# A change to a kernel

A Trainium2 kernel in Tile. Each change is traced through the code before it is run; then its result is given, and at the end why.

## The inputs

From the reference program:

~~~python
kernel_name = 'mk_gnn_resnorm_d4_gnn_r32_a3ec62'
~~~

The reference program's inputs, by name, type and shape:

~~~text
x: float32 [3125, 128]
src: int32 [100000]
dst: int32 [100000]
edge_attr_3: float32 [100000, 3]
edge_type_500: int32 [100000]
edge_type_8: int32 [100000]
node_type_4: int32 [3125]
L0_gnn_z: float32 [500, 64]
L0_gnn_Wc_w: float32 [192, 128]
L0_gnn_P_w: float32 [320, 128]
L0_gnn_y_w: float32 [128, 8]
L0_gnn_residual_weight: float32 [1]
L1_gnn_W1: float32 [128, 128]
L1_gnn_b1: float32 [128]
L1_gnn_W2: float32 [128, 128]
L1_gnn_b2: float32 [128]
L2_gnn_Wq: float32 [128, 128]
L2_gnn_Wk: float32 [128, 128]
L2_gnn_Wv: float32 [128, 128]
L2_gnn_We: float32 [3, 4]
L2_gnn_Wo: float32 [128, 128]
L2_gnn_bo: float32 [128]
L2_gnn_Wm: float32 [256, 128]
L2_gnn_bm: float32 [128]
L3_gnn_W_Q: float32 [4, 128, 128]
L3_gnn_W_K: float32 [4, 128, 128]
L3_gnn_W_V: float32 [4, 128, 128]
L3_gnn_W_edge: float32 [8, 128, 128]
L3_gnn_mu: float32 [8]
~~~

## The kernel

This version passes the check below. Parts that the changes do not touch are left out, as marked.

~~~python
from contextlib import ExitStack
import concourse.bass as bass
import concourse.tile as tile
from concourse import mybir
from concourse.masks import make_identity
from concourse._compat import with_exitstack
F32 = mybir.dt.float32
F16 = mybir.dt.float16
BF16 = mybir.dt.bfloat16
I32 = mybir.dt.int32
AF = mybir.ActivationFunctionType
OP = mybir.AluOpType
AX = mybir.AxisListType
PSUM = bass.MemoryType.PSUM
DRAM = bass.MemoryType.DRAM
P = 128
N = 3125
NT = 25
NP = NT * P
E = 100000
# ... lines 21 to 24 left out
W = 8
D = 128
# ... lines 27 to 29 left out
NET = 8
H = 8
R = 64
HC = 2 * D + H
# ... lines 34 to 36 left out
CAP = [57, 42, 40, 39, 38, 37, 36, 35, 35, 34, 33, 33, 32, 31, 31, 30, 30, 29, 28, 28, 27, 26, 25, 24, 21]
assert len(CAP) == NT
OFF = [sum(CAP[:t]) for t in range(NT + 1)]
NS = OFF[NT]
PW = 6
ETAIL = 128
# ... lines 43 to 51 left out
def chunks(t):
    return [(s, min(W, CAP[t] - s)) for s in range(0, CAP[t], W)]
def segments(t):
    cs = chunks(t)
    n = -(-len(cs) // 3)
    runs = [cs[i * len(cs) // n:(i + 1) * len(cs) // n] for i in range(n)]
    return [(run[0][0], sum(run[-1]), run) for run in runs]
def runs(t):
    n = (3 * CAP[t] + 2 * W) // (4 * W)
    k, part = CAP[t] // W, CAP[t] % W
    rest = [part] * (part > 0) + [W] * (k - n)
    k = n + len(rest)
    cs, s = [], 0
    for i in range(k):
        mult = (i + 1) * n // k > i * n // k
        w = W if mult else rest.pop(0)
        cs.append((s, w, mult))
        s += w
    m = -(-k // 3)
    return [cs[i * k // m:(i + 1) * k // m] for i in range(m)]
@with_exitstack
def tile_gnn(ctx, tc, a, out):
    nc = tc.nc
    V, A, G, T = nc.vector, nc.scalar, nc.gpsimd, nc.tensor
    const = ctx.enter_context(tc.tile_pool(name="const", bufs=1))
    dram = ctx.enter_context(tc.tile_pool(name="dram", bufs=1, space=DRAM))
    late = ctx.enter_context(tc.tile_pool(name="late", bufs=1))
    early = ExitStack()
    slots = early.enter_context(tc.tile_pool(name="slots", bufs=1))
# ... lines 81 to 104 left out
    before = const.tile([P, SUP * P], BF16, name="before")
# ... lines 106 to 209 left out
    def edge_table(key, unsorted, payload, between):
        table = dram.tile([E + ETAIL, PW], I32, name="edge_table")
        keep = const.tile([P, NT, 4], F32, name="order_sb_d")
        with tc.tile_pool(name="key_d", bufs=1) as kp, tc.tile_pool(name="kw_d", bufs=3) as kw, \
                tc.tile_pool(name="kps_d", bufs=1, space=PSUM) as ps:
# ... lines 215 to 231 left out
            run = kp.tile([P, NT + 1, P], BF16, name="run")
# ... lines 233 to 241 left out
            total = kp.tile([P, P], F32, name="total")
# ... lines 243 to 251 left out
                at = kw.tile([P, 4, P], F32, name="at")
# ... lines 253 to 278 left out
            for t in range(NT):
                put = kw.tile([P, NT, 4], F32, name="put")
# ... lines 281 to 284 left out
            with tc.If(unsorted > 0):
# ... lines 286 to 288 left out
                def put(c, pos):
                    unordered("edge_table", scatter(table, pos, payload[:, c, :], bounds_check=E - 1,
                                                    oob_is_err=False), "places differ")
# ... lines 292 to 310 left out
    V.tensor_scalar(yw8, yw, 0.8, None, op0=OP.mult)
    zq = slots.tile([P, NK, 4 * R], BF16, name="zq")
    G.memset(zq[:, :, 3 * R:], 0.0)
    def tables(tp, ps):
        yw2 = tp.tile([P, H], F32, name="yw2", bufs=1)
        V.tensor_scalar(yw2, yw, 0.2, None, op0=OP.mult)
# ... lines 317 to 325 left out
        def table(src, n, width, w, dst, parts=None):
            for r in range(0, dst.shape[0], P):
                k = min(P, n - r)
                xt = tp.tile([P, width], F32, name=f"xt{width}")
                if k < P:
                    G.memset(xt, 0.0)
                nc.sync.dma_start(xt[:k], src[r:r + k])
                xps = ps.tile([P, P], F32, name="xps", tag="ohT_ps")
                T.transpose(xps[:width], xt, ident)
                xT = tp.tile([P, P], F32, name="xT")
                A.activation(xT[:width], xps[:width], AF.Copy)
                hps = ps.tile([P, HC], F32, name="hps", tag="look", bufs=2)
                T.matmul(hps, xT[:width], w, start=True, stop=True)
                h = tp.tile([P, HC + R], F32, name="h")
                A.activation(h[:, :HC], hps, AF.Copy)
                if parts is not None:
                    V.tensor_copy(h[:, HC:], xt)
                    rest = tp.tile([P, R], F32, name="rest")
                    for i in range(3):
                        p = parts[:, r // P, i * R:(i + 1) * R]
                        V.tensor_copy(p, xt if i == 0 else rest)
                        if i < 2:
                            V.tensor_sub(rest, xt if i == 0 else rest, p)
                nc.sync.dma_start(dst[r:r + P], h[:, :dst.shape[1]])
        table(a["L0_gnn_z"], NREL, R, zw[:R], z_tab, zq)
        table(a["x"], N, D, w0[:, D:D + HC], h_tab)
    with tc.tile_pool(name="edges", bufs=1) as ep:
# ... lines 353 to 388 left out
        with tc.tile_pool(name="fallp", bufs=1, space=PSUM) as ps:
# ... lines 390 to 411 left out
    od = Order("d", order_d)
# ... lines 413 to 418 left out
    with tc.tile_pool(name="overp", bufs=1, space=PSUM) as ps:
# ... lines 420 to 423 left out
        V.tensor_scalar(rounds, rounds0, 3, None, op0=OP.arith_shift_right)
# ... lines 425 to 431 left out
    with tc.tile_pool(name="srcp", bufs=1) as sp, tc.tile_pool(name="srcq", bufs=2, space=PSUM) as ps:
# ... lines 433 to 442 left out
            live = sp.tile([P, max(CAP)], F32, name="live", bufs=2)
# ... lines 444 to 449 left out
        V.tensor_scalar(rel, rel, float(PADREL), None, op0=OP.add)
        V.tensor_scalar(srcs, srcs, float(NP), None, op0=OP.add)
        digit = sp.tile([P, NS], I32, name="digit")
        V.tensor_scalar(digit, srcs, 127, None, op0=OP.bitwise_and)
        V.tensor_scalar(srclo, digit, 1.0, None, op0=OP.add)
        V.tensor_scalar(digit, srcs, 7, None, op0=OP.arith_shift_right)
# ... lines 456 to 479 left out
    def count_up(pool, ps):
        up = ps.tile([P, P, 2], BF16, name="c_up")
        of = up.rearrange("p d s -> p (d s)")
        ri = pool.tile([P, 1], I32, name="c_ri")
        V.tensor_copy(ri, rowid)
        V.tensor_scalar(ri, ri, 1, None, op0=OP.arith_shift_right)
# ... lines 486 to 492 left out
    def one_hots(to, nums, n, up, of=P):
# ... lines 494 to 498 left out
    def counts(t, cp, ps, up):
# ... lines 500 to 508 left out
        V.tensor_tensor_scan(inc, oh, oh, 0.0, op0=OP.add, op1=OP.max)
# ... lines 510 to 535 left out
        for s0 in range(0, n, SG):
# ... lines 537 to 549 left out
            for s in range(k):
                T.matmul(perm, ohb[:, s // 2, :, s % 2], oha[:, s // 2, :, :, s % 2], start=(s0 + s == 0),
                         stop=(s0 + s == n - 1))
        ends = cp.tile([P, 2, NAX + NAX % 2], BF16, name="c_ends")
        V.tensor_scalar(ends[:, 0, :NA], perm[:, :NA], -1.0, None, op0=OP.add)
        A.activation(ends[:, 1, :NA], perm[:, NA:], AF.Copy)
        cs = cp.tile([P, NP], BF16, name="c_sb")
        for c in range(NCW):
# ... lines 558 to 572 left out
            A.activation(cs[:, c * CW:c * CW + w], cps[:, :w], AF.Copy)
# ... lines 574 to 582 left out
    def behind(pool, body):
        cur = pool.tile([P, NT], F32, name="cur", bufs=1)
        V.tensor_add(cur, od.start, caps)
        left = pool.tile([P, NT], F32, name="left", bufs=1)
        V.tensor_sub(left, od.deg, caps)
        trips = nc.values_load(rounds, min_val=0, max_val=E)
        with tc.For_i(0, trips, 1):
            live = pool.tile([P, NT], F32, name="live")
            V.tensor_scalar(live, left, 0.0, None, op0=OP.is_gt)
# ... lines 592 to 595 left out
            for t in range(NT):
# ... lines 597 to 599 left out
                V.tensor_scalar(mk, slotid[:, :W], left[:, t:t + 1], NEG, op0=OP.is_ge, op1=OP.mult)
                on = pool.tile([P, W], F32, name="on")
                V.tensor_scalar(on, slotid[:, :W], left[:, t:t + 1], None, op0=OP.is_lt)
                rl = pool.tile([P, W], I32, name="rl")
                V.scalar_tensor_tensor(rl, pl[:, :, 1], float(-PADREL), on, op0=OP.add, op1=OP.mult)
                V.tensor_scalar(rl, rl, float(PADREL), None, op0=OP.add)
                body(t, pl, mk, rl)
            V.tensor_scalar(cur, cur, float(W), None, op0=OP.add)
            V.tensor_scalar(left, left, float(-W), None, op0=OP.add)
    def softmax(pool, lg, n, heads, m, l, ex=None):
        corr, rest = weights(pool, lg, n, heads, m, l, ex)
        rest()
        return corr
    def weights(pool, lg, n, heads, m, l, ex=None):
        ex = lg if ex is None else ex
        mx = pool.tile([P, heads], F32, name="mx")
        V.tensor_reduce(mx, lg.rearrange("p s h -> p h s"), AX.X, OP.max)
        mn = pool.tile([P, heads], F32, name="mn")
        V.tensor_max(mn, m, mx)
        corr = pool.tile([P, heads], F32, name="corr")
        V.tensor_sub(corr, m, mn)
        V.tensor_sub(lg, lg, mn.unsqueeze(1).to_broadcast([P, n, heads]))
        A.activation(ex, lg, AF.Exp)
        A.activation(corr, corr, AF.Exp)
        def rest():
            V.tensor_copy(m, mn)
            sm = pool.tile([P, heads], F32, name="sm")
            V.tensor_reduce(sm, ex.rearrange("p s h -> p h s"), AX.X, OP.add)
            V.tensor_mul(l, l, corr)
            V.tensor_add(l, l, sm)
        return corr, rest
    def faded(acc, corr, heads):
        acch = acc.rearrange("p (h d) -> p h d", h=heads)
        V.tensor_mul(acch, acch, corr.unsqueeze(2).to_broadcast([P, heads, D // heads]))
    def transposed(pool, ps, x, name, tag="tp"):
# ... lines 635 to 637 left out
        A.activation(xT, tp, AF.Copy)
        return xT
    def layernorm(pool, dst, y, t):
# ... lines 641 to 646 left out
        A.activation(sd, sd, AF.Sqrt)
# ... lines 648 to 656 left out
    def put(table, o, t, rows):
        unordered(f"rows_{table.name}", scatter(table, o.ids(t), rows), "nodes differ")
    x1_tab = dram.tile([NP, D], F32, name="x1_tab")
    xq_tab = dram.tile([NP, 2 * D], F32, name="xq_tab")
    kv_tab = dram.tile([NP, 2 * D], F32, name="kv_tab")
    ktv_tab = dram.tile([NP, NET * 2 * D], F32, name="ktv_tab")
    u_tab = dram.tile([P, NT * 3 * D], BF16, name="u_tab")
    sums_tab = dram.tile([NP, D + R], F32, name="sums_tab")
    with tc.tile_pool(name="l0", bufs=2) as wp, tc.tile_pool(name="l0s", bufs=1) as sp, \
            tc.tile_pool(name="l0p", bufs=2, space=PSUM) as ps, tc.tile_pool(name="l0q", bufs=1, space=PSUM) as ps1, \
# ... lines 667 to 673 left out
        gates = sp.tile([1, 2 * sum(len(run) for t in range(NT) for run in runs(t))], F32, name="gates")
# ... lines 675 to 677 left out
        nc.sync.dma_start(sums_tab.rearrange("(t p) d -> p t d", p=P),
                          nosum.unsqueeze(1).to_broadcast([P, NT, D + R]))
# ... lines 680 to 683 left out
        def own(t):
            x = wp.tile([P, D], F32, name="x", bufs=3)
            G.memset(x, 0.0)
            gather(x, a["x"], od.ids(t), bounds_check=N - 1, oob_is_err=False)
            return x
        def prologue(t, x):
# ... lines 690 to 693 left out
            A.activation(hw, pw, AF.Copy)
            hq = wp.tile([P, 3, D], BF16, name="hq")
            A.activation(hq[:, 0, :], pw[:, :D], AF.Copy)
            hrest = wp.tile([P, D], F32, name="hrest")
            V.tensor_sub(hrest, pw[:, :D], hq[:, 0, :])
            A.activation(hq[:, 1, :], hrest, AF.Copy)
            V.tensor_sub(hq[:, 2, :], hrest, hq[:, 1, :])
            return hw, hq
        def argument(hq, k):
            pre = ps.tile([P, 4, P], F32, name="pre")
            for i in range(3):
                T.matmul(pre[:, :k], hq[:, i, :], identb.unsqueeze(1).to_broadcast([P, k, P]), start=(i == 0),
                         stop=False)
            return pre
        def logits(pre, k, lg_ps, g=None):
            low = wp.tile([P, 4, P], F32, name="low")
            A.activation(low[:, :k], pre[:, :k], AF.Relu)
            if g is not None:
                A.activation(gates[:1, g:g + 1], low[:1, 0, :1], AF.Copy)
            for s in range(k):
                T.matmul(lg_ps[:, s, :], low[:, s, :], yw8, start=True, stop=True)
        def halved(v, n, last=None):
            while n > 2:
# ... lines 717 to 719 left out
            if n == 2:
                V.tensor_add(v[:, 0] if last is None else last, v[:, 0], v[:, 1])
        def held(rows, g):
            if g is not None and g >= LEAD:
                G.tensor_copy(rows[:1, :, 0], gates[:1, g - LEAD:g - LEAD + 1].to_broadcast([1, rows.shape[1]]))
        def gathered(hq, idx, rl, n, za, lg_ps, g=None):
            hs = wp.tile([P, W, HC], F32, name="hs", bufs=8)
            zs = wp.tile([P, W, HC + R], F32, name="zs")
            for s in range(n):
                if s % 4 == 0:
                    held(hs[:, s:min(s + 4, n)], None if g is None else g + s // 4)
                gather(hs[:, s, :], h_tab, idx(s))
                gather(zs[:, s, :], z_tab, rl[:, s:s + 1])
            V.tensor_add(hs[:, :n], hs[:, :n], zs[:, :n, :HC])
            halved(zs[:, :, HC:], n)
            V.tensor_add(za, za, zs[:, 0, HC:])
            for s0 in range(0, n, 4):
                k = min(4, n - s0)
                pre = argument(hq, k)
                for s in range(k):
                    T.matmul(pre[:, s, :], hs[:, s0 + s, :D], ident, start=False, stop=(s == k - 1))
                logits(pre, k, lg_ps[:, s0:s0 + k], None if g is None else g + s0 // 4)
# ... lines 742 to 749 stand in the diff
                              .to_broadcast([P, n * P]))
            ohs = []
            for i in range(NK):
                oh = wp.tile([P, W * P], BF16, name="oh", bufs=NK + 2)
                V.tensor_scalar(oh[:, :n * P], rb[:, :n * P], relid[:, i:i + 1], None, op0=OP.is_equal)
                ohs.append(oh)
            zT = wp.tile([P, W * P], F32, name="zT")
            for s0 in range(0, n, 4):
                k = min(4, n - s0)
                cols = slice(s0 * P, (s0 + k) * P)
# ... lines 760 to 764 left out
                A.activation(zT[:, cols], zps, AF.Copy)
                pre = argument(hq, k)
                T.matmul(pre[:, :k], zw[:, :D], zT[:, cols], start=False, stop=False)
                for s in range(k):
                    T.matmul(pre[:, s, :], hs[:, s0 + s, :D], ident, start=False, stop=(s == k - 1))
                logits(pre, k, lg_ps[:, s0:s0 + k], g + s0 // 4)
            for s0 in range(0, n, 3):
                k = min(3, n - s0)
                t_ps = ps1.tile([P, 3, HC - D], F32, name="t_ps")
                for s in range(k):
                    T.matmul(t_ps[:, s, :], zT[:, (s0 + s) * P:(s0 + s + 1) * P], zw[:, D:], start=True, stop=True)
                V.tensor_add(hs[:, s0:s0 + k, D:], hs[:, s0:s0 + k, D:], t_ps[:, :k])
            assert n == W
# ... lines 778 to 780 left out
            halved(zh, W // 2, zbT if first else None)
            if not first:
                V.tensor_add(zbT, zbT, zh[:, 0])
            return hs
        def masked(lg_ps, hss, n, mk):
            lg = wp.tile([P, max(CAP), H], F32, name="lgs")
            for s0, w, hs in hss:
                V.tensor_add(lg[:, s0:s0 + w], lg_ps[:, s0:s0 + w], hs[:, :w, 2 * D:])
            V.tensor_add(lg[:, :n], lg[:, :n], mk.unsqueeze(2).to_broadcast([P, n, H]))
            return lg
        def spread(ac, hs, ex, n):
            val = hs[:, :n, D:2 * D]
            valh = val.rearrange("p s (h d) -> p s h d", h=H)
            V.tensor_tensor(valh, valh, ex.unsqueeze(3).to_broadcast([P, n, H, D // H]), op=OP.mult)
            halved(hs[:, :, D:2 * D], n)
            V.tensor_add(ac, ac, hs[:, 0, D:2 * D])
        def behind0(t, pl, mk, rl):
            _, hq = prologue(t, own(t))
            ac, za, az = sums_of(t)
            lg_ps = ps1.tile([P, max(CAP), H], F32, name="lg")
            hs = gathered(hq, lambda s: pl[:, s, 0:1], rl, W, za, lg_ps)
            lg = masked(lg_ps, [(0, W, hs)], W, mk)
            corr = softmax(wp, lg[:, :W], W, H, m[:, t, :], l[:, t, :])
            faded(ac, corr, H)
            spread(ac, hs, lg[:, :W], W)
# ... lines 806 to 808 left out
        def all_counts():
            for t in range(NT):
                yield from counts(t, cp, ps1, up)
        steps = all_counts()
        n_steps = sum(4 + -(-CAP[t] // SG) + NCW for t in range(NT))
        done = 0.0
        def close(t, x, hw, ac, za, zbT):
# ... lines 816 to 818 left out
            A.activation(zaT, zaT_ps[:R], AF.Copy)
# ... lines 820 to 823 left out
            V.tensor_scalar(zb, zb_ps, od.rdeg[:, t:t + 1], None, op0=OP.mult)
# ... lines 825 to 837 left out
            A.activation(mf[:, 1:, :], mf[:, 1:, :], AF.Exp)
            V.tensor_mul(l[:, t, :], l[:, t, :], mf[:, 2, :])
            V.tensor_add(l[:, t, :], l[:, t, :], mf[:, 1, :])
            rl = wp.tile([P, H], F32, name="rcl")
            V.reciprocal(rl, l[:, t, :])
            V.tensor_mul(mf[:, 1:, :], mf[:, 1:, :], rl.unsqueeze(1).to_broadcast([P, 2, H]))
            def heads(ap):
                return ap.rearrange("p (h d) -> p h d", h=H)
            ts = self_[:, D:]
            V.tensor_mul(heads(ac), heads(ac), mf[:, 2, :].unsqueeze(2).to_broadcast([P, H, D // H]))
            V.tensor_mul(heads(ts), heads(ts), mf[:, 1, :].unsqueeze(2).to_broadcast([P, H, D // H]))
            V.tensor_add(ac, ac, ts)
            V.scalar_tensor_tensor(ac, x, rw, ac, op0=OP.mult, op1=OP.add)
            V.scalar_tensor_tensor(ac, ac, 0.2, ac, op0=OP.mult, op1=OP.max)
            has = wp.tile([P, 2], F32, name="has")
            V.tensor_scalar(has[:, 0:1], od.deg[:, t:t + 1], 0.0, None, op0=OP.is_gt)
            V.tensor_scalar(has[:, 1:2], od.deg[:, t:t + 1], 0.0, 1.0, op0=OP.is_le, op1=OP.add)
# ... lines 855 to 863 stand in the diff
            u3 = wp.tile([P, 3, D], BF16, name="u3")
            A.activation(u3[:, 0, :], u_ps, AF.Copy)
            rest = wp.tile([P, D], F32, name="rest")
            V.tensor_sub(rest, u_ps, u3[:, 0, :])
            V.tensor_copy(u3[:, 1, :], rest)
            V.tensor_sub(u3[:, 2, :], rest, u3[:, 1, :])
# ... lines 870 to 876 stand in the diff
                owed.pop(0)()
# ... lines 878 to 894 stand in the diff
                        unset = False
                    else:
# ... lines 897 to 902 stand in the diff
                    while done > 0:
                        next(steps, None)
                        done -= 1
                s0, s1 = run[0][0], sum(run[-1][:2])
                with tc.high_priority(offset=AHEAD):
                    lg = masked(lg_ps[:, s0:s1], hss, s1 - s0, mask[:, OFF[t] + s0:OFF[t] + s1])
                    corr, rest = weights(wp, lg[:, :s1 - s0], s1 - s0, H, m[:, t, :], l[:, t, :])
                    faded(ac, corr, H)
                    rest()
                for q, w, hs in hss:
# ... lines 913 to 918 stand in the diff
    bias = mid.tile([P, NS, H2], F32, name="bias")
    idx3 = mid.tile([P, NS], I32, name="idx3")
    we = row_of(mid, a["L2_gnn_We"].rearrange("k h -> (k h)"), 3 * H2, "we")
    with ExitStack() as ctx1, tc.tile_pool(name="l1", bufs=2) as wp, tc.tile_pool(name="l1s", bufs=1) as sp:
        u1 = sp.tile([P, NT, 3, D], BF16, name="u1")
        nc.sync.dma_start(u1, u_tab.rearrange("p (t k d) -> p t k d", t=NT, k=3))
        more = sp.tile([P, 1], F32, name="more")
        V.tensor_reduce(more, crowd, AX.X, OP.max)
        V.tensor_scalar(more, more, 0.0, None, op0=OP.is_gt)
# ... lines 928 to 930 left out
        V.tensor_add(generali, more[0:1, :], roundf)
        general = nc.values_load(generali, min_val=0, max_val=E)
        rows = sp.tile([1, 1], I32, name="rows")
        sums = sp.tile([P, NP], F32, name="sums")
        G.memset(sums, 0.0)
        with tc.If(general > 0):
            with tc.tile_pool(name="l1g", bufs=1) as gp, tc.tile_pool(name="l1gp", bufs=1, space=PSUM) as ps:
# ... lines 938 to 942 left out
                V.tensor_reduce(mostd, od.deg, AX.X, OP.max)
                T.transpose(mostp, mostd.to_broadcast([P, P]), ident)
                mosti = gp.tile([1, 1], I32, name="mosti")
                V.tensor_reduce(mosti, mostp[0:1, :], AX.X, OP.max)
                V.tensor_scalar(mosti, mosti, float(W - 1), None, op0=OP.add)
                V.tensor_scalar(rows, mosti, 3, None, op0=OP.arith_shift_right)
                trips = nc.values_load(rows, min_val=0, max_val=E)
                yg = [ps.tile([P, CW], F32, name=f"yg{c}") for c in range(NCW)]
                for t in range(NT):
# ... lines 952 to 954 left out
                    V.tensor_copy(cur, od.start[:, t:t + 1])
                    left = gp.tile([P, 1], F32, name="left")
                    V.tensor_copy(left, od.deg[:, t:t + 1])
                    with tc.For_i(0, trips, 1):
                        live = gp.tile([P, 1], F32, name="live1")
                        V.tensor_scalar(live, left, 0.0, None, op0=OP.is_gt)
# ... lines 961 to 966 left out
                        on = gp.tile([P, W], F32, name="on")
                        V.tensor_scalar(on, slotid[:, :W], left, None, op0=OP.is_lt)
                        at = gp.tile([P, W], F32, name="at")
# ... lines 970 to 974 left out
                        V.tensor_scalar(left, left, float(-W), None, op0=OP.add)
# ... lines 976 to 989 left out
        ps1 = ctx1.enter_context(tc.tile_pool(name="l1p", bufs=1, space=PSUM))
# ... lines 991 to 995 left out
        for i, k in enumerate("qkv"):
            nc.sync.dma_start(wqkv2[:, i * D:(i + 1) * D], a[f"L2_gnn_W{k}"])
        deg1 = sp.tile([P, NT], F32, name="deg1")
        V.tensor_scalar(deg1, outdeg, 1.0, None, op0=OP.max)
# ... lines 1000 to 1008 left out
        nc.sync.dma_start(xn, x1_tab.rearrange("(t p) d -> p t d", p=P))
        with tc.tile_pool(name="l1pay", bufs=1) as pp:
# ... lines 1011 to 1013 left out
            for h in range(H2):
                for k in range(3):
                    V.scalar_tensor_tensor(bias[:, :, h], pays.bitcast(F32)[:, :, 3 + k],
                                           we[:, k * H2 + h:k * H2 + h + 1], mask if k == 0 else bias[:, :, h],
                                           op0=OP.mult, op1=OP.add)
        for c in range(NCW):
# ... lines 1020 to 1029 left out
            A.activation(hT[:, :w], hT[:, :w], AF.Relu)
            for i in range(w // P):
# ... lines 1032 to 1043 left out
                kv = wp.tile([P, 2 * D], F32, name="kv")
                A.activation(kv, p_ps[:, D:], AF.Copy)
                nc.sync.dma_start(kv_tab[j * P:(j + 1) * P], kv)
# ... lines 1047 to 1053 left out
    def query(ps, q, scale):
        qp = ps.tile([P, D], F32, name="qp", bufs=2)
        A.activation(qp, q, AF.Copy, scale=scale)
        return qp
    def keyed(kv, qp, n):
        k = kv[:, :n, :D]
        V.tensor_mul(k, k, qp.unsqueeze(1).to_broadcast([P, n, D]))
    def scored(kv, n, heads, lg):
        V.tensor_reduce(lg, kv[:, :n, :D].rearrange("p s (h d) -> p s h d", h=heads), AX.X, OP.add)
    def weighed(kv, n, heads, ex):
        v = kv[:, :n, D:].rearrange("p s (h d) -> p s h d", h=heads)
        V.tensor_tensor(v, v, ex.unsqueeze(3).to_broadcast([P, n, heads, D // heads]), op=OP.mult)
    def summed(pool, kv, n):
        u = pool.tile([P, D], F32, name="u", bufs=3)
        V.tensor_reduce(u, kv[:, :n, D:].rearrange("p s d -> p d s"), AX.X, OP.add)
        return u
    def least(pool, lg, heads):
        mx = pool.tile([P, heads], F32, name="mx")
        V.tensor_reduce(mx, lg.rearrange("p s h -> p h s"), AX.X, OP.min)
        return mx
    def merged(pool, lg, n, heads, m, l, ex):
        mx = least(pool, lg, heads)
        mn = pool.tile([P, heads], F32, name="mn")
        V.tensor_tensor(mn, m, mx, op=OP.min)
        corr = pool.tile([P, heads], F32, name="corr")
        V.tensor_sub(corr, mn, m)
        V.tensor_sub(lg, lg, mn.unsqueeze(1).to_broadcast([P, n, heads]))
        A.activation(ex, lg, AF.Exp, scale=-1.0)
        A.activation(corr, corr, AF.Exp)
        V.tensor_copy(m, mn)
        sm = pool.tile([P, heads], F32, name="sm")
        V.tensor_reduce(sm, ex.rearrange("p s h -> p h s"), AX.X, OP.add)
        V.tensor_mul(l, l, corr)
        V.tensor_add(l, l, sm)
        return corr
# ... lines 1089 to 1103 stand in the diff
        V.tensor_scalar(dst, y, mv[:, 0:1], rs, op0=OP.subtract, op1=OP.mult)
    class Lanes:
        def __init__(self):
            self.now, self.lanes = 0, {k: [] for k in LANES}
        def add(self, lane, steps, wait=0):
            self.lanes[lane].append([steps, self.now + wait])
        def busy(self):
            return any(self.lanes.values())
        def slot(self):
            self.now += 1
            for lane in self.lanes.values():
                if lane and self.now > lane[0][1]:
                    wait = next(lane[0][0], None)
                    if wait is None:
                        lane.pop(0)
                    else:
                        lane[0][1] = self.now + wait
    class Group:
        def __init__(self, k, t, run, lg):
            self.k, self.t, self.run, self.lg = k, t, run, lg
            self.s0, self.s1 = run[0][0], sum(run[-1])
            self.n, self.o = self.s1 - self.s0, OFF[t] + self.s0
            self.kvs, self.open, self.left, self.begun = [], True, len(run), 0
    def passes(pool, heads, groups, rows, chain, faded_in, added, finished):
        lanes, ready = Lanes(), []
        def opened(g, ex):
# ... lines 1130 to 1137 stand in the diff
                while g.open:
                    yield 0
                finished(lanes, g.t)
            yield 0
        def beat(key=None, score=None):
            part = ready.pop(0) if ready else None
            if key:
                key()
# ... lines 1146 to 1175 stand in the diff
        weT = we.rearrange("p (k h) -> p h k", k=3)
        m = sp.tile([P, NT, H2], F32, name="m")
        V.memset(m, -LOW)
        ml = sp.tile([P, NT, H2], F32, name="ml")
        l = sp.tile([P, NT, H2], F32, name="l")
        V.memset(l, 0.0)
        V.memset(accb, 0.0)
# ... lines 1183 to 1189 stand in the diff
        def query2(t):
# ... lines 1191 to 1197 stand in the diff
            V.tensor_tensor(eb, pl.bitcast(F32)[:, :, 3:6].unsqueeze(2).to_broadcast([P, W, H2, 3]),
                            weT.unsqueeze(1).to_broadcast([P, W, H2, 3]), op=OP.mult)
            ebs = sp.tile([P, W, H2], F32, name="ebs")
            V.tensor_reduce(ebs, eb, AX.X, OP.add)
# ... lines 1202 to 1208 stand in the diff
            V.tensor_add(accb[:, t, :], accb[:, t, :], summed(wp, kv, W))
        behind(wp, behind2)
        wo = load(sp, a["L2_gnn_Wo"], "wo")
        bo = sp.tile([P, 1], F32, name="bo")
        nc.sync.dma_start(bo, a["L2_gnn_bo"].rearrange("(p o) -> p o", o=1))
        wm = sp.tile([P, 2, D], F32, name="wm")
        nc.sync.dma_start(wm, a["L2_gnn_Wm"].rearrange("(k p) o -> p k o", p=P))
        bm = row_of(sp, a["L2_gnn_bm"], D, "bm")
        NTY = 4
        wqkv = sp.tile([P, NTY, 3 * D], F32, name="wqkv")
        for i, k in enumerate("QKV"):
            nc.sync.dma_start(wqkv[:, :, i * D:(i + 1) * D], a[f"L3_gnn_W_{k}"].rearrange("t i o -> i t o"))
        wed = sp.tile([P, NET, D], F32, name="wed")
        nc.sync.dma_start(wed, a["L3_gnn_W_edge"].rearrange("t i o -> i t o"))
        mu = row_of(sp, a["L3_gnn_mu"], NET, "mu")
        V.tensor_scalar(mu, mu, D ** -0.5, None, op0=OP.mult)
        is_t = sp.tile([P, NTY, NT], F32, name="is_t")
        for k in range(NTY):
            V.tensor_scalar(is_t[:, k, :], od.type, float(k), None, op0=OP.is_equal)
        def closing(t, scale):
            an = wp.tile([P, D], F32, name="an")
# ... lines 1230 to 1271 stand in the diff
                T.matmul(e_ps, kT, wed[:, e0:e0 + 4, :], start=True, stop=True)
# ... lines 1273 to 1279 stand in the diff
                yield 0
            out_rows(t, rows)
        def put3(t, rows):
            put(ktv_tab, od, t, rows.rearrange("p e f -> p (e f)"))
# ... lines 1284 to 1345 stand in the diff
        qps = {0: query2(0)}
        tops = {t: m[:, t, :] for t in range(NT)}
        def main2(g, c0, w):
            kv = rows2(lambda s: srcx[:, OFF[g.t] + c0 + s:OFF[g.t] + c0 + s + 1], w)
            if c0 == 0 and g.t + 1 < NT:
                qps[g.t + 1] = query2(g.t + 1)
            return kv, qps[g.t]
        with tc.manual_schedule(engines=ORDERED):
            passes(wp, H2, groups2(), main2, chain2, fade2, add2, finished2)
        mx = sp.tile([P, 1], F32, name="mx_all")
        V.tensor_reduce(mx, ml, AX.XY, OP.min)
        mt = ps1.tile([P, P], F32, name="tp")
        T.transpose(mt, mx.to_broadcast([P, P]), ident)
        top = sp.tile([P, 1], F32, name="top")
        V.tensor_reduce(top, mt, AX.X, OP.min)
        f = sp.tile([P, NT, H2], F32, name="f")
        A.activation(f, ml, AF.Exp, scale=-1.0, bias=top)
        has2 = sp.tile([P, NT, H2], F32, name="has2")
        V.tensor_scalar(has2, l, 0.0, None, op0=OP.is_gt)
        V.tensor_mul(l, l, f)
        few = sp.tile([P, NT, H2], F32, name="few")
        V.scalar_tensor_tensor(few, l, 1e-12, has2, op0=OP.is_lt, op1=OP.mult)
        few1 = sp.tile([P, 1], F32, name="few1")
        V.tensor_reduce(few1, few, AX.XY, OP.add)
        few_ps = ps1.tile([1, 1], F32, name="few_ps", tag="tp")
        T.matmul(few_ps, few1, ones[:, :1], start=True, stop=True)
        fewi = sp.tile([1, 1], I32, name="fewi")
        V.tensor_copy(fewi, few_ps)
        again = nc.values_load(fewi, min_val=0, max_val=NP * H2)
        with tc.If(again > 0):
            V.tensor_scalar(l, l, 1e-12, None, op0=OP.max)
            rl2 = sp.tile([P, NT, H2], F32, name="rl2")
# ... lines 1378 to 1386 stand in the diff
                    pass
    with tc.tile_pool(name="l3", bufs=2) as wp, tc.tile_pool(name="l3s", bufs=1) as sp, \
            tc.tile_pool(name="l3p", bufs=1, space=PSUM) as ps1:
        ktv = ktv_tab.rearrange("n (e f) -> (n e) f", e=NET)
        m = sp.tile([P, NT, 1], F32, name="m")
        V.memset(m, 1e9)
# ... lines 1393 to 1395 left out
        def rows3(idx, n):
            kv = wp.tile([P, W, 2 * D], F32, name="kv", bufs=14)
            for s in range(n):
                gather(kv[:, s, :], ktv, idx(s))
            return kv
        def query3(t):
            return query(ps1, qb[:, t, :], -1.0)
        def behind3(t, pl, mk, rl):
            kv = rows3(lambda s: pl[:, s, 2:3], W)
            lg = wp.tile([P, max(CAP), 1], F32, name="lg", bufs=3)[:, :W]
            keyed(kv, query3(t), W)
            scored(kv, W, 1, lg)
            V.tensor_sub(lg[:, :, 0], lg[:, :, 0], mk)
            ex = ps1.tile([P, max(CAP), 1], F32, name="ex", bufs=3)[:, :W]
            corr = merged(wp, lg, W, 1, m[:, t, :], l[:, t, :], ex)
            faded(accb[:, t, :], corr, 1)
            weighed(kv, W, 1, ex)
            V.tensor_add(accb[:, t, :], accb[:, t, :], summed(wp, kv, W))
        behind(wp, behind3)
        def chain3(g, lanes, opened, older):
# ... lines 1416 to 1419 left out
            mx = least(wp, g.lg[:, :n], 1)
            yield 0
            mn = wp.tile([P, 1], F32, name="mn")
            V.tensor_tensor(mn, m[:, t, :], mx, op=OP.min)
            yield 0
            while older(g):
                yield 0
            ex = ps1.tile([P, max(CAP), 1], F32, name="ex", bufs=3)[:, :n]
            corr = wp.tile([P, 1], F32, name="corr3", bufs=3)
            sm = wp.tile([P, 1], F32, name="sm")
            A.activation(ex[:, :, 0], lg, AF.Exp, scale=-1.0, bias=mn, accum_out=sm)
            A.activation(corr, m[:, t, :], AF.Exp, scale=-1.0, bias=mn)
            yield 0
            g.corr = corr
            opened(g, ex)
            def total():
                V.scalar_tensor_tensor(l[:, t, :], l[:, t, :], corr, sm, op0=OP.mult, op1=OP.add)
                yield 0
                V.tensor_scalar(l[:, t, :], l[:, t, :], 1e-10, None, op0=OP.add)
                yield 0
                V.reciprocal(l[:, t, :], l[:, t, :])
                g.open = False
            lanes.add("total", total(), 1)
        def add3(g, u, first):
            ac = accb[:, g.t, :]
            if first:
                V.scalar_tensor_tensor(ac, ac, g.corr, u, op0=OP.mult, op1=OP.add)
            else:
                V.tensor_add(ac, ac, u)
        def put_out(t, o):
            unordered("out", scatter(out, od.ids(t), o, bounds_check=N - 1, oob_is_err=False), "nodes differ")
            yield 0
        def finished3(lanes, t):
            def steps():
                y = wp.tile([P, D], F32, name="y")
                V.scalar_tensor_tensor(y, accb[:, t, :], l[:, t, :], xb[:, t, :], op0=OP.mult, op1=OP.add)
                yield 0
                o = wp.tile([P, D], F32, name="o", bufs=4)
                yield from normed(wp, o, y, t)
                lanes.add("put", put_out(t, o), 20)
            lanes.add("close", steps())
        def groups3():
            for t in range(NT):
                g = Group(t, t, chunks(t), wp.tile([P, max(CAP), 1], F32, name="lg", bufs=3))
                g.last = True
                yield g
        qps = {0: query3(0)}
        def main3(g, c0, w):
            kv = rows3(lambda s: idx3[:, OFF[g.t] + c0 + s:OFF[g.t] + c0 + s + 1], w)
            if c0 == 0 and g.t + 1 < NT:
                qps[g.t + 1] = query3(g.t + 1)
            return kv, qps[g.t]
        with tc.manual_schedule(engines=ORDERED):
            passes(wp, 1, groups3(), main3, chain3, lambda g: None, add3, finished3)
def kernel(**inputs):
    import numpy as np
    import concourse.bacc as bacc
    from concourse.bass_utils import run_bass_kernel_spmd
# ... lines 1478 to 1487 left out
~~~

## The check

Each version is built for the chip and then run in the instruction-level simulator with its race detector on. The run must end, and the outputs must be finite and agree with the reference within bounds. A version can fail by a data race, a semaphore race, a deadlock, NaN or inf, wrong values, a read of memory that it has not written, or a refusal by the build. The simulator fills memory that was never written with NaN and refuses most reads of bytes that still belong to an earlier tile. Tile gives a tile its slot at its first write; tiles of one tag take their slots in the order in which the code first writes them, while other ready work may be reordered; a deadlock over slots is found when the kernel is built.

## Change 1, to the kernel above

~~~diff
--- before.py
+++ after.py
@@ -742,8 +742,9 @@
             return hs
         def multiplied(hq, o, n, zbT, first, lg_ps, g):
             hs = wp.tile([P, W, HC], F32, name="hs", bufs=8)
-            held(hs, g)
             for s in range(n):
+                if s % 4 == 0:
+                    held(hs[:, s:min(s + 4, n)], g + s // 4)
                 gather(hs[:, s, :], h_tab, srcx[:, o + s:o + s + 1])
             rb = wp.tile([P, W * P], F16, name="rb")
             nc.sync.dma_start(rb[:, :n * P], rel_tab[o:o + n].rearrange("(o s) p -> o (s p)", o=1)
@@ -855,9 +856,9 @@
             V.tensor_scalar(ac, ac, has[:, 0:1], None, op0=OP.mult)
             y = wp.tile([P, D], F32, name="y")
             V.scalar_tensor_tensor(y, x, has[:, 1:2], ac, op0=OP.mult, op1=OP.add)
-            x1 = wp.tile([P, D], F32, name="x1")
+            x1 = wp.tile([P, D], F32, name="x1", bufs=3)
             layernorm(wp, x1, y, t)
-            put(x1_tab, od, t, x1)
+            finished.append((t, x1))
             x1T = transposed(wp, ps1, x1, "xT", "misc")
             u_ps = ps1.tile([P, D], F32, name="u_ps", tag="misc")
             T.matmul(u_ps, x1T, w1T, start=True, stop=True)
@@ -870,7 +871,11 @@
             nc.sync.dma_start(u_tab[:, t * 3 * D:(t + 1) * 3 * D], u3.rearrange("p k d -> p (k d)"))
         x1st = own(0)
         ahead = x1st, prologue(0, x1st)
-        owed = []
+        owed, finished = [], []
+        def put_rows(keep):
+            while len(finished) > keep:
+                k, rows = finished.pop(0)
+                put(x1_tab, od, k, rows)
         g = 0
         def pay_some(parts):
             for _ in range(-(-len(owed) // parts) if owed else 0):
@@ -878,17 +883,17 @@
         for t in range(NT):
             n = CAP[t]
             x, (hw, hq) = ahead
-            if t + 1 < NT:
-                x_next = own(t + 1)
             ac, za, _ = sums_of(t)
             lg_ps = ps1.tile([P, max(CAP), H], F32, name="lg")
             zbT = wp.tile([P, P], F32, name="zbT")
             unset = True
-            for run in runs(t):
+            runs_t = runs(t)
+            for run in runs_t:
                 hss = []
                 for i, (s0, w, mult) in enumerate(run):
                     o = OFF[t] + s0
                     if s0 + w == n and t + 1 < NT:
+                        x_next = own(t + 1)
                         ahead = x_next, prologue(t + 1, x_next)
                     if mult:
                         hs = multiplied(hq, o, w, zbT, unset, lg_ps[:, s0:s0 + w], g)
@@ -897,6 +902,8 @@
                         hs = gathered(hq, lambda s: srcx[:, o + s:o + s + 1], rel[:, o:o + w], w, za,
                                       lg_ps[:, s0:s0 + w], g)
                     g += -(-w // 4)
+                    if run is runs_t[-1]:
+                        put_rows(1)
                     hss.append((s0 - run[0][0], w, hs))
                     pay_some(len(run) - i if len(runs(t)) > 1 else max(1, len(run) - 1 - i))
                     done += n_steps * w / NS
@@ -913,6 +920,7 @@
                     owed.append(lambda ac=ac, hs=hs, lg=lg, q=q, w=w: spread(ac, hs, lg[:, q:q + w], w))
             owed.append(lambda t=t, x=x, hw=hw, ac=ac, za=za, zbT=zbT: close(t, x, hw, ac, za, zbT))
         pay_some(1)
+        put_rows(0)
     early.close()
     H2 = 4
     mid = ctx.enter_context(tc.tile_pool(name="mid", bufs=1))
@@ -1089,15 +1097,15 @@
     def normed(pool, dst, y, t):
         st = pool.tile([P, 6], F32, name="bn_st")
         V.bn_stats(st, y)
-        yield 0
+        yield 1
         mv = pool.tile([P, 2], F32, name="bn_mv")
         V.bn_aggr(mv, st)
         sd = pool.tile([P, 1], F32, name="bn_sd")
         A.activation(sd, mv[:, 1:2], AF.Sqrt, bias=eps)
-        yield 1
+        yield 2
         rs = pool.tile([P, 1], F32, name="bn_rs")
         V.reciprocal(rs, sd)
-        yield 0
+        yield 1
         if t == NT - 1:
             V.tensor_mul(rs, rs, real)
             yield 0
@@ -1130,8 +1138,10 @@
             for (c0, w), kv in zip(g.run, g.kvs):
                 ready.append((g, kv, w, ex[:, c0 - g.s0:c0 - g.s0 + w]))
         def older(g):
-            return any(r[0].k < g.k - 1 for r in ready)
+            return any(h.left for h in under_way if h.k < g.k - 1)
         def add_up(g, u, first):
+            if first and faded_in(g):
+                yield 1
             added(g, u, first)
             g.left -= 1
             if not g.left and g.last:
@@ -1146,30 +1156,36 @@
             lanes.slot()
             if part:
                 g, kv, w, ex = part
-                first = g.left == len(g.run)
-                assert first or g.left == len(g.run) - g.begun
+                first = not g.begun
+                assert first or g.left == len(g.run) - g.begun or g.begun <= len(g.run)
                 g.begun += 1
                 weighed(kv, w, heads, ex)
-                if first:
-                    faded_in(g)
             lanes.slot()
+            if behind_a:
+                behind_a.pop(0)()
             if score:
-                score()
-                lanes.slot()
+                behind_a.append(score)
+            lanes.slot()
+            if behind_b:
+                behind_b.pop(0)()
             if part:
-                u = summed(pool, kv, w)
-                lanes.add("sum", add_up(g, u, first), 1)
+                behind_b.append(lambda: lanes.add("sum", add_up(g, summed(pool, kv, w), first), 1))
             lanes.slot()
+        behind_a, behind_b, under_way = [], [], []
         for g in groups:
+            under_way.append(g)
             for c0, w in g.run:
                 kv, qp = rows(g, c0, w)
                 g.kvs.append(kv)
-                beat(lambda: keyed(kv, qp, w), lambda: scored(kv, w, heads, g.lg[:, c0 - g.s0:c0 - g.s0 + w]))
-            lanes.add("chain", chain(g, lanes, opened, older))
-        while lanes.busy() or ready:
+                def score(g=g, c0=c0, w=w, kv=kv):
+                    scored(kv, w, heads, g.lg[:, c0 - g.s0:c0 - g.s0 + w])
+                    if c0 == g.run[-1][0]:
+                        lanes.add("chain", chain(g, lanes, opened, older), 1)
+                beat(lambda: keyed(kv, qp, w), score)
+        while lanes.busy() or ready or behind_a or behind_b:
             beat()
         return lanes
-    LANES = ("sum", "chain", "total", "close", "table", "put")
+    LANES = ("sum", "chain", "total", "close", "closed", "table", "rows", "put")
     ORDERED = {mybir.EngineType.DVE, mybir.EngineType.Activation}
     with tc.tile_pool(name="l2", bufs=2) as wp, tc.tile_pool(name="l2s", bufs=1) as sp, \
             tc.tile_pool(name="l2p", bufs=1, space=PSUM) as ps1:
@@ -1183,7 +1199,7 @@
         for t in range(NT):
             gather(xqb[:, t, :], xq_tab, od.ids(t))
         def rows2(idx, n):
-            kv = wp.tile([P, W, 2 * D], F32, name="kv", bufs=10)
+            kv = wp.tile([P, W, 2 * D], F32, name="kv", bufs=12)
             for s in range(n):
                 gather(kv[:, s, :], kv_tab, idx(s))
             return kv
@@ -1191,7 +1207,7 @@
             return query(ps1, qb[:, t, :], -(D // H2) ** -0.5)
         def behind2(t, pl, mk, rl):
             kv = rows2(lambda s: pl[:, s, 0:1], W)
-            lg = wp.tile([P, 3 * W, H2], F32, name="lg", bufs=3)[:, :W]
+            lg = wp.tile([P, 3 * W + 1, H2], F32, name="lg", bufs=3)[:, :W]
             keyed(kv, query2(t), W)
             scored(kv, W, H2, lg)
             eb = sp.tile([P, W, H2, 3], F32, name="eb")
@@ -1202,7 +1218,7 @@
             V.tensor_add(ebs, ebs, mk.unsqueeze(2).to_broadcast([P, W, H2]))
             V.tensor_sub(lg, lg, ebs)
             V.scalar_tensor_tensor(lg, lg, 0.2, lg, op0=OP.mult, op1=OP.min)
-            ex = ps1.tile([P, 3 * W, H2], F32, name="ex", bufs=2)[:, :W]
+            ex = ps1.tile([P, 3 * W + 1, H2], F32, name="ex", bufs=2)[:, :W]
             corr = merged(wp, lg, W, H2, m[:, t, :], l[:, t, :], ex)
             faded(accb[:, t, :], corr, H2)
             weighed(kv, W, H2, ex)
@@ -1230,42 +1246,47 @@
             V.tensor_tensor(an.rearrange("p (h d) -> p h d", h=H2),
                             accb[:, t, :].rearrange("p (h d) -> p h d", h=H2),
                             scale.unsqueeze(2).to_broadcast([P, H2, D // H2]), op=OP.mult)
+            yield 1
             aT = transposed(wp, ps1, an, "aT")
             o_ps = ps1.tile([P, P], F32, name="o_ps", tag="dense")
             T.matmul(o_ps, wo, aT, start=True, stop=True)
+            yield 2
             oT = wp.tile([P, P], F32, name="oT")
             A.activation(oT, o_ps, AF.Identity, bias=bo)
             xT = transposed(wp, ps1, xb[:, t, :], "xT")
             h_ps = ps1.tile([P, D], F32, name="h_ps", tag="dense")
             T.matmul(h_ps, xT, wm[:, 0, :], start=True, stop=False)
             T.matmul(h_ps, oT, wm[:, 1, :], start=False, stop=True)
-            yield 2
+            return h_ps
+        def closed(t, h_ps):
             y = wp.tile([P, D], F32, name="y")
             V.tensor_add(y, h_ps, bm)
-            yield 0
+            yield 1
             V.scalar_tensor_tensor(y, y, 0.0, xb[:, t, :], op0=OP.max, op1=OP.add)
-            yield 0
+            yield 1
             yield from normed(wp, xb[:, t, :], y, t)
         def masks(t):
-            of = wp.tile([P, NTY, P], F32, name="of")
+            of = wp.tile([P, NTY, P], F32, name="of", bufs=1)
             for k in range(NTY):
                 V.tensor_scalar(of[:, k, :], ident, is_t[:, k, t:t + 1], None, op0=OP.mult)
                 yield 0
             return of
-        def table3(t, of, out_rows):
+        def typed(t, of):
             xk_ps = ps1.tile([P, NTY, P], F32, name="xk_ps", tag="t3", bufs=2)
             T.matmul(xk_ps, xb[:, t, :], of, start=True, stop=True)
-            yield 0
+            yield 2
             xkT = wp.tile([P, NTY, P], F32, name="xkT", bufs=1)
             A.activation(xkT, xk_ps, AF.Copy)
             p_ps = ps1.tile([P, 3 * D], F32, name="p_ps", tag="t3", bufs=2)
             for k in range(NTY):
                 T.matmul(p_ps, xkT[:, k, :], wqkv[:, k, :], start=(k == 0), stop=(k == NTY - 1))
-            yield 1
+            yield 3
             qkv = wp.tile([P, 3 * D], F32, name="qkv")
             A.activation(qkv, p_ps, AF.Copy)
+            return qkv
+        def table3(t, qkv, out_rows):
             kT = transposed(wp, ps1, qkv[:, D:2 * D], "kT")
-            rows = wp.tile([P, NET, 2 * D], F32, name="rows")
+            rows = wp.tile([P, NET, 2 * D], F32, name="rows", bufs=1)
             es = []
             for e0 in range(0, NET, 4):
                 e_ps = ps1.tile([P, 4, D], F32, name="e_ps", tag="t3", bufs=2)
@@ -1273,7 +1294,7 @@
                 es.append(e_ps)
             A.activation(rows[:, :, D:], qkv[:, 2 * D:].unsqueeze(1).to_broadcast([P, NET, D]), AF.Copy)
             V.tensor_copy(qb[:, t, :], qkv[:, :D])
-            yield 1
+            yield 2
             for i, e_ps in enumerate(es):
                 V.tensor_mul(rows[:, 4 * i:4 * i + 4, :D], e_ps,
                              mu[:, 4 * i:4 * i + 4].unsqueeze(2).to_broadcast([P, 4, D]))
@@ -1284,62 +1305,61 @@
             yield 0
         def chain2(g, lanes, opened, older):
             n, t = g.n, g.t
-            lg = g.lg[:, :n]
+            lg, all_ = g.lg[:, :n], g.lg[:, :n + 1]
             V.tensor_sub(lg, lg, bias[:, g.o:g.o + n])
-            yield 0
+            V.tensor_copy(g.lg[:, n, :], tops[t])
+            yield 1
             V.scalar_tensor_tensor(lg, lg, 0.2, lg, op0=OP.mult, op1=OP.min)
-            yield 0
-            mx = least(wp, lg, H2)
-            yield 0
+            yield 1
             mn = ml[:, t, :] if g.last else wp.tile([P, H2], F32, name="mn")
-            V.tensor_tensor(mn, tops[t], mx, op=OP.min)
-            yield 0
-            corr = wp.tile([P, H2], F32, name="corr3", bufs=3)
-            V.tensor_sub(corr, mn, tops[t])
+            V.tensor_reduce(mn, all_.rearrange("p s h -> p h s"), AX.X, OP.min)
             tops[t] = mn
-            yield 0
+            yield 1
             while older(g):
                 yield 0
-            V.tensor_sub(lg, lg, mn.unsqueeze(1).to_broadcast([P, n, H2]))
-            ex = ps1.tile([P, 3 * W, H2], F32, name="ex", bufs=2)[:, :n]
-            A.activation(corr, corr, AF.Exp)
-            A.activation(ex, lg, AF.Exp, scale=-1.0)
-            yield 0
-            g.corr = corr
+            V.tensor_sub(all_, all_, mn.unsqueeze(1).to_broadcast([P, n + 1, H2]))
+            ex = ps1.tile([P, 3 * W + 1, H2], F32, name="ex", bufs=2)[:, :n + 1]
+            A.activation(ex, all_, AF.Exp, scale=-1.0)
+            yield 2
+            corr = g.corr = ex[:, n, :]
             opened(g, ex)
             def total():
                 sm = wp.tile([P, H2], F32, name="sm")
-                V.tensor_reduce(sm, ex.rearrange("p s h -> p h s"), AX.X, OP.add)
-                yield 0
+                V.tensor_reduce(sm, ex[:, :n].rearrange("p s h -> p h s"), AX.X, OP.add)
                 V.tensor_mul(l[:, t, :], l[:, t, :], corr)
-                yield 0
+                yield 1
                 V.tensor_add(l[:, t, :], l[:, t, :], sm)
                 g.open = False
             lanes.add("total", total(), 1)
         def fade2(g):
             faded(accb[:, g.t, :], g.corr, H2)
+            return True
         def add2(g, u, first):
             V.tensor_add(accb[:, g.t, :], accb[:, g.t, :], u)
         def finished2(lanes, t):
             def out_rows(t, rows):
-                lanes.add("put", put3(t, rows), 16)
+                lanes.add("put", put3(t, rows), 8)
             def steps():
                 rl = wp.tile([P, H2], F32, name="rl")
                 V.tensor_scalar(rl, l[:, t, :], 1e-12, None, op0=OP.max)
-                yield 0
+                yield 1
                 V.reciprocal(rl, rl)
-                yield 0
-                yield from closing(t, rl)
-                lanes.add("table", table())
+                yield 1
+                h_ps = yield from closing(t, rl)
+                lanes.add("closed", more(h_ps), 3)
+            def more(h_ps):
+                yield from closed(t, h_ps)
+                lanes.add("table", table(), 1)
             def table():
                 of = yield from masks(t)
-                yield from table3(t, of, out_rows)
-            lanes.add("close", steps())
+                qkv = yield from typed(t, of)
+                lanes.add("rows", table3(t, qkv, out_rows), 1)
+            lanes.add("close", steps(), 1)
         def groups2():
             k = 0
             for t in range(NT):
                 for s0, s1, run in segments(t):
-                    g = Group(k, t, run, wp.tile([P, 3 * W, H2], F32, name="lg", bufs=3))
+                    g = Group(k, t, run, wp.tile([P, 3 * W + 1, H2], F32, name="lg", bufs=3))
                     g.last = s1 == CAP[t]
                     k += 1
                     yield g
@@ -1378,9 +1398,11 @@
             V.reciprocal(rl2, l)
             V.tensor_mul(f, f, rl2)
             def anew(t):
-                yield from closing(t, f[:, t, :])
+                h_ps = yield from closing(t, f[:, t, :])
+                yield from closed(t, h_ps)
                 of = yield from masks(t)
-                yield from table3(t, of, lambda t, rows: list(put3(t, rows)))
+                qkv = yield from typed(t, of)
+                yield from table3(t, qkv, lambda t, rows: list(put3(t, rows)))
             for t in range(NT):
                 gather(xqb[:, t, :], xq_tab, od.ids(t))
                 for _ in anew(t):
~~~

### Trace

1. The hunks, in order.
 - `multiplied`: `held` is now called per four rows of `hs`.
 - `close`: `x1` gets `bufs=3`, and its scatter moves into `finished`/`put_rows`.
 - Layer 0 loop: `own(t + 1)` moves to the last chunk; `put_rows(1)` and `put_rows(0)` are added.
 - `normed`: longer yields.
 - `older`, `add_up`, `beat` and `passes`: score and sum are delayed a beat; the chain starts from the last score.
 - Lanes "closed" and "rows" are added; `kv` goes from 10 to 12; `lg` and `ex` gain one row.
 - `closing`, `closed`, `typed`, `table3`: split, with `of` and `rows` at `bufs=1`.
 - `chain2` and `total`: fewer instructions, longer yields; `fade2` returns True.
 - `finished2` and `anew`: rewired to these parts.

2. `held(hs[:, s:min(s + 4, n)], g + s // 4)`. With n = W = 8 this writes column 0 of rows 0..3 and 4..7 on partition 0 before the gathers of those rows. It reads gate `g + s//4 - LEAD`; `logits` writes gate `g + s0//4` for the same grouping, and `g += -(-w // 4)` advances by 2. The value of LEAD is left out. `gathered` uses the same form, and the gathers overwrite the placed values. Nothing further shows here.

3. `x1`, bufs=3. `close(t)` runs from `owed` during tile t+1 and appends (t, x1). `put_rows(1)` in the last run of each tile puts all but the newest. At tile t+2 the list can hold t and t+1, so t is put by then or one tile later. `x1` of t+3 is written during t+4. At most three are alive. `put_rows(0)` flushes the end before `x1_tab` is read. Closed.

4. `x_next = own(t + 1)` is under `s0 + w == n and t + 1 < NT`, directly before its use in `prologue`. The last chunk always satisfies `s0 + w == n`, so `ahead` is set every tile. `x` has three slots; `x` of t is last used in `close(t)` in tile t+1. Closed.

5. New row in `lg`: `V.tensor_copy(g.lg[:, n, :], tops[t])` writes index n. Largest n: runs of 3 chunks give 24, and the tile has `3 * W + 1` = 25 rows. Row n is written before the reduce over `all_`. min over scores and the old top equals the former `mn`. Row n becomes top − mn, and exp with scale −1 gives exp(mn − top), the former `corr`. The arithmetic holds. `ex` is 25·4·4 = 400 bytes per partition, inside a 2 KiB bank.

6. Layer 3 through the new `passes`: the lambda for `faded_in` returns None, so no yield; `add3` with `first` folds in `g.corr`. `first = not g.begun` holds for the first part of each group. Closed.

7. Emission times in `passes`. `beat` calls `lanes.slot()` four times unconditionally: in beat b they are numbered 4b+1 (after key), 4b+2 (after weighed), 4b+3 (after the `behind_a` pop), 4b+4 (after the `behind_b` pop). A score appended in beat b is popped in beat b+1, with now = 4(b+1)+2. The last chunk's score adds the chain with wait 1, so `self.now > lane[0][1]` first holds at 4(b+1)+4.

8. How many slots does one `chain2` occupy its lane? Started at s: sub and copy, `yield 1`; s+2: stt, `yield 1`; s+4: reduce, `yield 1`; s+6: `older` test, then the sub over `all_` and the exp, `yield 2`; s+9: `opened`, `lanes.add("total", ...)`, generator ends and `lane.pop(0)`. The next chain can begin at s+10. Only `lane[0]` is stepped, so chains are serial with a period of at least 10 slots.

9. How often does a group arrive? `segments` with 3-chunk runs arrives every 12 slots. Five chunks (CAP 33..40) split 2,3: 20 slots for two groups, break-even. Four chunks (CAP 32, 31, 31, 30, 30, 29, 28, 28, 27, 26, 25): n = 2, runs 2,2, so 8 slots per group. That is eleven tiles, 22 consecutive groups arriving every 8 slots against a period of 10. The removed chain stepped one slot at a time (about 7 slots) and kept up. The main loop does not wait for the chain; it just emits beats. So the lag grows by at least 2 slots per group.

10. Does the lag meet a buffer limit? Let B be the first beat of the first 2-chunk group, q = 0. Group q starts at beat B+2q, its last score is in beat B+2q+2, and its chain would start at 4B+8q+12. With the serial lane it starts no earlier than 4B+12+10q, and the sub over `all_` is emitted no earlier than slot 4B+18+10q. `lg` has `bufs=3`, so the first score of group q+3 takes the slot of group q. That score is in beat B+2q+7 at now = 4B+8q+30.
 - q = 0: sub at 4B+18, score of group 3 after 4B+30. In order.
 - q = 6: sub at 4B+78, score of group 9 after 4B+78. Just in order.
 - q = 7: sub at 4B+88, score of group 10 after 4B+86. Out of order.
 - q = 18: sub at 4B+198, score of group 21 after 4B+174. Far out of order.

11. Is emission order binding? `with tc.manual_schedule(engines=ORDERED):` with ORDERED = {DVE, Activation} wraps this call, and the lanes exist to set that order. Its builder code is not printed; its name and argument say the code's order is kept on those engines. On VectorE the `tensor_reduce` of `scored` for group 10 then stands before `V.tensor_sub(all_, ...)` of group 7. The reduce needs the slot of group 7's `lg`, released only after that sub and the exp behind it. Each waits on the other: a cycle.

12. Does `kv` meet the same fate? In a 2-chunk group, `opened` comes at 4B+21+10q, and summing follows weighing by a beat. With 12 buffers, the `keyed` of chunk i+12 must follow the `summed` of chunk i. At q = 18 `opened` comes no earlier than slot 4B+201, beat B+50, so weighing is in B+51 and summing in B+52. The group's first chunk is beat B+36, and its slot is wanted by `keyed` at B+48. This too is reversed, later than the `lg` cycle.

13. `older` now also waits for `h.left` of group k−2, which can only delay a chain further, so the bound in step 10 is a lower bound on the lag.

14. Ranking: the arithmetic and first writes close. The `lg` slot cycle among the 2-chunk groups of layer 2 is independent of runtime timing, since it follows from emission order alone, and a slot deadlock is found at build, ahead of any simulated fault. The remaining doubt is whether `manual_schedule` orders strictly. The forecast is a deadlock over slots.

Verdict before the run: it deadlocks (chance of passing: 14 in 100).

### Result

The version deadlocked.

~~~text
DeadlockException: Deadlock detected!
Tile lg_45262 (needed by I-45349, InstTensorReduce from kernel.py::1070) is waiting for a slot of tag 'lg' (without tag= or offset=, a tile's tag is its name) of pool 'l2' (bufs=3); all of that tag's slots are held by lg_44964, lg_45065, lg_45169.
Tile kv_45454 (needed by I-45457, InstDMACopy from kernel.py::84) is waiting for a slot of tag 'kv' (without tag= or offset=, a tile's tag is its name) of pool 'l2' (bufs=12); all of that tag's slots are held by kv_44877, kv_44928, kv_44965, kv_45018, kv_45066, kv_45122, kv_45170, kv_45211, kv_45263, kv_45322, kv_45360, kv_45413.
If the tiles on a line above must be live at the same time, raise bufs= for their tag or give some of them another tag.
  line 1507, in kernel: with tile.TileContext(nc) as tc:
~~~

## Trying a fix

Steps 8 to 11 found this: `lg_45262`'s `InstTensorReduce` needs one of three `lg` slots whose releasing `V.tensor_sub` the ten-slot chain emits later; waiting `kv_45454` is step 12's. `chain2` needs a period below eight slots, so its exp half gets its own lane.

~~~diff
--- before.py
+++ after.py
@@ -1186,5 +1186,5 @@
             beat()
         return lanes
-    LANES = ("sum", "chain", "total", "close", "closed", "table", "rows", "put")
+    LANES = ("sum", "chain", "exps", "total", "close", "closed", "table", "rows", "put")
     ORDERED = {mybir.EngineType.DVE, mybir.EngineType.Activation}
     with tc.tile_pool(name="l2", bufs=2) as wp, tc.tile_pool(name="l2s", bufs=1) as sp, \
@@ -1315,21 +1315,22 @@
             V.tensor_reduce(mn, all_.rearrange("p s h -> p h s"), AX.X, OP.min)
             tops[t] = mn
-            yield 1
-            while older(g):
-                yield 0
-            V.tensor_sub(all_, all_, mn.unsqueeze(1).to_broadcast([P, n + 1, H2]))
-            ex = ps1.tile([P, 3 * W + 1, H2], F32, name="ex", bufs=2)[:, :n + 1]
-            A.activation(ex, all_, AF.Exp, scale=-1.0)
-            yield 2
-            corr = g.corr = ex[:, n, :]
-            opened(g, ex)
-            def total():
-                sm = wp.tile([P, H2], F32, name="sm")
-                V.tensor_reduce(sm, ex[:, :n].rearrange("p s h -> p h s"), AX.X, OP.add)
-                V.tensor_mul(l[:, t, :], l[:, t, :], corr)
-                yield 1
-                V.tensor_add(l[:, t, :], l[:, t, :], sm)
-                g.open = False
-            lanes.add("total", total(), 1)
+            def exps():
+                while older(g):
+                    yield 0
+                V.tensor_sub(all_, all_, mn.unsqueeze(1).to_broadcast([P, n + 1, H2]))
+                ex = ps1.tile([P, 3 * W + 1, H2], F32, name="ex", bufs=2)[:, :n + 1]
+                A.activation(ex, all_, AF.Exp, scale=-1.0)
+                yield 2
+                corr = g.corr = ex[:, n, :]
+                opened(g, ex)
+                def total():
+                    sm = wp.tile([P, H2], F32, name="sm")
+                    V.tensor_reduce(sm, ex[:, :n].rearrange("p s h -> p h s"), AX.X, OP.add)
+                    V.tensor_mul(l[:, t, :], l[:, t, :], corr)
+                    yield 1
+                    V.tensor_add(l[:, t, :], l[:, t, :], sm)
+                    g.open = False
+                lanes.add("total", total(), 1)
+            lanes.add("exps", exps(), 1)
         def fade2(g):
             faded(accb[:, g.t, :], g.corr, H2)
~~~

The halves occupy five and four slots, below the eight between two-chunk groups. `older` holds the sub to 4b+25 for a group starting at beat b; the score of group q+3 follows slot 4b+30. Weighing lags seven beats, within twelve `kv` buffers. `tops[t]` is set before the next chain reads it. No space is added. The risk is a later fault hidden so far, such as the single `rows` buffer or layer 3. Chance of passing: 77 in 100.

The patched version passed the check.

The run confirms that the build gets past both waiting tags with `lg` at three slots and `kv` at twelve; the patched version was not run on a chip. The patch cures the fault and keeps the spacing of the longer yields: the `yield 1` that it deletes after the reduce is replaced by the wait of 1 in `lanes.add("exps", exps(), 1)`. The forecast's 4b+25 is not exact for the first two-chunk group: recounted, its sub comes at 4b+21, which is earlier. The weighing lag is seven beats at most. The text before the patch is wrong to call the wait of `kv_45454` step 12's. By the ids, its chunk is keyed three beats after the blocked score. Its gather is not on an ordered engine and only ran ahead until the twelve slots were full, while VectorE stood at that score and could not free any. Neither feared later fault appeared.

## Why change 1 failed

The rule comes from the code: with `bufs=3`, a group's first score needs the `lg` slot of the third group before it, and `lanes.slot()` steps only `lane[0]`, so chains in one lane run one after another. A lane that holds each group longer than the time between arrivals builds up a lag for as long as such arrivals last, and a count of slots that fits a steady lag can then run out. The kernel before the change also had three slots. Its `yield 0` chain took 7 slots a group, which protected it. The build stops during ordering, so no program exists.

The trace in hindsight. Steps 8 to 10 decided it. Recounted, the period of 10, the arrival of 8 and the 22 groups stand, and so does the reversal at q = 7 as a bound. At q = 6, step 10 says "Just in order", because it takes the lane as free at 4B+12. The three-chunk group just before (CAP 33) starts its chain at 4B+4 at the earliest and holds the lane until 4B+13. The sub of group 6 therefore comes no earlier than 4B+80, behind a score emitted after 4B+78. The first reversal is at group 6 or earlier, and the forecast is unchanged. The message supports the picture: each of the three held `lg` ids is followed by two `kv` ids, which fits two-chunk groups. Step 11 guessed at `manual_schedule`, whose code is not printed; the deadlock bears out that the order binds here. The `kv` reversal of step 12 is a later effect of the same lag, not a separate cause: the patched version keeps twelve `kv` slots and passes. Step 2 met a left-out value, LEAD, for nothing decisive.

To carry over. When yields are added to steps that share a serial lane under a manual schedule, compare the slots one item holds the lane with the slots between arrivals, then compare the lag with `bufs` of each tile the item must release.
